# Early decay exponentials for two scan steps, staged in idle SBUF buffers

A Trainium2 kernel in raw Bass, reviewed for correctness before it was run.

## The reference

~~~python
import numpy as np
import jax
import jax.numpy as jnp
def _softmax(x, axis=-1):
    return jax.nn.softmax(x, axis=axis)
def _gelu(x):
    return jax.nn.gelu(x, approximate=True)
def _silu(x):
    return jax.nn.silu(x)
def _sigmoid(x):
    return jax.nn.sigmoid(x)
def _layernorm(x, axis=-1, eps=1e-05):
    m = jnp.mean(x, axis=axis, keepdims=True)
    v = jnp.var(x, axis=axis, keepdims=True)
    return (x - m) / jnp.sqrt(v + eps)
def _scatter_add(tgt, idx, src, axis=0):
    return tgt.at[idx].add(src)
def _segment_sum(src, seg, n):
    return jax.ops.segment_sum(src, seg, n)
kernel_name = 'mk_seq_postln_d1_jaxref_r4_e660eb'
def setup_inputs(seed: int=0):
    np.random.seed(seed)
    _w = jnp.asarray
    def _L0_attn_setup():
        import jax, jax.numpy as jnp
        import numpy as np
        import math
        EPS = 1e-05
        K = 4
        N = 16
        def _causal_depthwise_conv(x, w, b):
            c = x.shape[-1]
            y = jax.lax.conv_general_dilated(x, w, window_strides=(1,), padding=[(K - 1, 0)], dimension_numbers=('NWC', 'WIO', 'NWC'), feature_group_count=c)
            return y + b
        key = jax.random.key(seed)
        b, l, d = (1, 512, 256)
        di = 2 * d
        dt_rank = math.ceil(d / 16)
        ks = jax.random.split(key, 8)
        s = 0.02
        return {'x': jax.random.normal(ks[0], (b, l, d), jnp.float32), 'norm_scale': jnp.ones((d,), jnp.float32), 'w_in': jax.random.normal(ks[1], (d, 4 * d), jnp.float32) * s, 'conv_w': jax.random.normal(ks[2], (K, 1, di), jnp.float32) * 0.2, 'conv_b': jnp.zeros((di,), jnp.float32), 'A_log': jax.random.normal(ks[3], (di, N), jnp.float32) * 0.5, 'D': jax.random.normal(ks[4], (di,), jnp.float32) * 0.1, 'w_xproj': jax.random.normal(ks[5], (di, dt_rank + 2 * N), jnp.float32) * s, 'w_dt': jax.random.normal(ks[6], (dt_rank, di), jnp.float32) * s, 'b_dt': jnp.zeros((di,), jnp.float32), 'w_out': jax.random.normal(ks[7], (di, d), jnp.float32) * s}
    _L0_attn_in = _L0_attn_setup()
    def _L0_ffn_setup():
        import jax, jax.numpy as jnp
        import numpy as np
        D, H, O, E, TOPK = (256, 1024, 256, 8, 2)
        B, S = (4, 256)
        key = jax.random.key(seed)
        ks = jax.random.split(key, 12)
        std = 0.02
        return {'hidden_states': jax.random.normal(ks[0], (B, S, D), dtype=jnp.float32), 'norm_weight': jnp.ones((D,), dtype=jnp.float32), 'router_w': jax.random.normal(ks[1], (E, D), dtype=jnp.float32) * std, 'sw1': jax.random.normal(ks[2], (D, H), dtype=jnp.float32) * (1.0 / np.sqrt(D)), 'sb1': jnp.zeros((H,), dtype=jnp.float32), 'sw2': jax.random.normal(ks[3], (H, O), dtype=jnp.float32) * (1.0 / np.sqrt(H)), 'sb2': jnp.zeros((O,), dtype=jnp.float32), 'ew1': jax.random.normal(ks[4], (E, D, H), dtype=jnp.float32) * (1.0 / np.sqrt(D)), 'eb1': jnp.zeros((E, H), dtype=jnp.float32), 'ew2': jax.random.normal(ks[5], (E, H, O), dtype=jnp.float32) * (1.0 / np.sqrt(H)), 'eb2': jnp.zeros((E, O), dtype=jnp.float32)}
    _L0_ffn_in = _L0_ffn_setup()
    _d = {'L0_attn_x': _L0_attn_in['x'], 'L0_attn_norm_scale': _L0_attn_in['norm_scale'], 'L0_attn_w_in': _L0_attn_in['w_in'], 'L0_attn_conv_w': _L0_attn_in['conv_w'], 'L0_attn_conv_b': _L0_attn_in['conv_b'], 'L0_attn_A_log': _L0_attn_in['A_log'], 'L0_attn_D': _L0_attn_in['D'], 'L0_attn_w_xproj': _L0_attn_in['w_xproj'], 'L0_attn_w_dt': _L0_attn_in['w_dt'], 'L0_attn_b_dt': _L0_attn_in['b_dt'], 'L0_attn_w_out': _L0_attn_in['w_out'], 'L0_ffn_norm_weight': _L0_ffn_in['norm_weight'], 'L0_ffn_router_w': _L0_ffn_in['router_w'], 'L0_ffn_sw1': _L0_ffn_in['sw1'], 'L0_ffn_sb1': _L0_ffn_in['sb1'], 'L0_ffn_sw2': _L0_ffn_in['sw2'], 'L0_ffn_sb2': _L0_ffn_in['sb2'], 'L0_ffn_ew1': _L0_ffn_in['ew1'], 'L0_ffn_eb1': _L0_ffn_in['eb1'], 'L0_ffn_ew2': _L0_ffn_in['ew2'], 'L0_ffn_eb2': _L0_ffn_in['eb2']}
    _x0 = _d['L0_attn_x']
    _d['L0_attn_x'] = jax.random.normal(jax.random.fold_in(jax.random.key(seed), 1), (4, 1024, 256), dtype=_x0.dtype)
    del _x0
    return _d
def reference(L0_attn_x, L0_attn_norm_scale, L0_attn_w_in, L0_attn_conv_w, L0_attn_conv_b, L0_attn_A_log, L0_attn_D, L0_attn_w_xproj, L0_attn_w_dt, L0_attn_b_dt, L0_attn_w_out, L0_ffn_norm_weight, L0_ffn_router_w, L0_ffn_sw1, L0_ffn_sb1, L0_ffn_sw2, L0_ffn_sb2, L0_ffn_ew1, L0_ffn_eb1, L0_ffn_ew2, L0_ffn_eb2):
    def _L0_attn_ref(x, norm_scale, w_in, conv_w, conv_b, A_log, D, w_xproj, w_dt, b_dt, w_out):
        import jax, jax.numpy as jnp
        import numpy as np
        import math
        EPS = 1e-05
        K = 4
        N = 16
        def _causal_depthwise_conv(x, w, b):
            c = x.shape[-1]
            y = jax.lax.conv_general_dilated(x, w, window_strides=(1,), padding=[(K - 1, 0)], dimension_numbers=('NWC', 'WIO', 'NWC'), feature_group_count=c)
            return y + b
        dt_rank = w_dt.shape[0]
        h = x * jax.lax.rsqrt(jnp.mean(x * x, axis=-1, keepdims=True) + EPS) * norm_scale
        h = h @ w_in
        xs, res = jnp.split(h, 2, axis=-1)
        res = jax.nn.silu(res)
        xs = jax.nn.silu(_causal_depthwise_conv(xs, conv_w, conv_b))
        proj = xs @ w_xproj
        delta, B, C = jnp.split(proj, [dt_rank, dt_rank + N], axis=-1)
        delta = jax.nn.softplus(delta @ w_dt + b_dt)
        A = -jnp.exp(A_log)
        deltaA = jnp.exp(delta[..., None] * A)
        deltaBx = (delta * xs)[..., None] * B[:, :, None, :]
        def combine(e_i, e_j):
            a_i, b_i = e_i
            a_j, b_j = e_j
            return (a_i * a_j, a_j * b_i + b_j)
        _, ys = jax.lax.associative_scan(combine, (deltaA, deltaBx), axis=1)
        y = jnp.einsum('blcn,bln->blc', ys, C)
        out = (y + xs * D) * res
        return x + out @ w_out
    def _L0_ffn_ref(hidden_states, norm_weight, router_w, sw1, sb1, sw2, sb2, ew1, eb1, ew2, eb2):
        import jax, jax.numpy as jnp
        import numpy as np
        D, H, O, E, TOPK = (256, 1024, 256, 8, 2)
        B, S = (4, 256)
        b, s, d = hidden_states.shape
        var = jnp.mean(jnp.square(hidden_states), axis=-1, keepdims=True)
        normed = hidden_states * jax.lax.rsqrt(var + 1e-08) * norm_weight
        shared = jnp.maximum(normed @ sw1 + sb1, 0.0) @ sw2 + sb2
        flat = normed.reshape(-1, d)
        T = flat.shape[0]
        probs = jax.nn.sigmoid(flat @ router_w.T)
        scores, idx = jax.lax.top_k(probs, TOPK)
        w = scores / (jnp.sum(scores, axis=-1, keepdims=True) + 1e-06)
        comb = jnp.zeros((T, E), dtype=flat.dtype)
        comb = comb.at[jnp.arange(T)[:, None], idx].add(w)
        h = jnp.maximum(jnp.einsum('td,edh->teh', flat, ew1) + eb1[None, :, :], 0.0)
        eo = jnp.einsum('teh,eho->teo', h, ew2) + eb2[None, :, :]
        routed = jnp.einsum('teo,te->to', eo, comb)
        return shared + routed.reshape(b, s, -1)
    x = L0_attn_x
    x = _layernorm(x + _L0_attn_ref(x, L0_attn_norm_scale, L0_attn_w_in, L0_attn_conv_w, L0_attn_conv_b, L0_attn_A_log, L0_attn_D, L0_attn_w_xproj, L0_attn_w_dt, L0_attn_b_dt, L0_attn_w_out), axis=-1)
    x = _layernorm(x + _L0_ffn_ref(x, L0_ffn_norm_weight, L0_ffn_router_w, L0_ffn_sw1, L0_ffn_sb1, L0_ffn_sw2, L0_ffn_sb2, L0_ffn_ew1, L0_ffn_eb1, L0_ffn_ew2, L0_ffn_eb2), axis=-1)
    return x
_drawn_inputs = setup_inputs
def setup_inputs(seed=0):
    import zlib
    import numpy as np
    out = dict(_drawn_inputs(seed))
    spreads = {'L0_attn_norm_scale': (1.0, 0.6),
     'L0_attn_conv_b': (0.0, 0.8),
     'L0_attn_b_dt': (0.0, 0.8),
     'L0_ffn_norm_weight': (1.0, 0.2),
     'L0_ffn_sb1': (0.0, 0.1),
     'L0_ffn_sb2': (0.0, 0.1),
     'L0_ffn_eb1': (0.0, 0.1),
     'L0_ffn_eb2': (0.0, 0.1)}
    factors = {'L0_attn_w_in': 8.0,
     'L0_attn_conv_w': 8.0,
     'L0_attn_A_log': 8.0,
     'L0_attn_D': 8.0,
     'L0_attn_w_xproj': 8.0,
     'L0_attn_w_dt': 8.0,
     'L0_attn_w_out': 8.0}
    for name, (base, spread) in spreads.items():
        noise = np.random.default_rng([zlib.crc32(name.encode()), seed]).standard_normal(out[name].shape)
        drawn = base * np.exp(spread * noise) if base else spread * noise
        out[name] = jnp.asarray(drawn.astype(out[name].dtype))
    for name, factor in factors.items():
        out[name] = (out[name] * factor).astype(out[name].dtype)
    return out
~~~

## The kernel before

This version passed the check below.

Parts that the change does not touch are left out, as marked.

~~~python
from contextlib import ExitStack
import concourse.bass as bass
from concourse import mybir
ALU = mybir.AluOpType
ACT = mybir.ActivationFunctionType
F32 = mybir.dt.float32
I32 = mybir.dt.int32
U32 = mybir.dt.uint32
AX_X = mybir.AxisListType.X
ds = bass.ds
P = 128
TC = 512
NSUB = TC // P
class Chain:
    def __init__(self, eng, sem):
        self.eng, self.sem, self.before, self.n = eng, sem, 0, 0
    def start(self, before):
        self.before, self.n = before, 0
    def done(self, instruction):
        instruction.then_inc(self.sem, 1)
        self.n += 1
        return self
    def wait(self):
        self.eng.wait_ge(self.sem, self.before + self.n)
def build(nc, x, norm_scale, w_in, conv_w, conv_b, A_log, D_skip, w_xproj, w_dt, b_dt, w_out,
          norm_weight, router_w, sw1, sb1, sw2, sb2, ew1, eb1, ew2, eb2, out):
    NB, L, D = x.shape
    T = NB * L
    NT = T // TC
    HALVES = L // TC
    NSUBS = T // P
    DI = w_in.shape[1] // 2
    CH = DI // P
    N = A_log.shape[1]
    R = w_dt.shape[0]
    K = conv_w.shape[0]
    DC = D // P
    E, H = eb1.shape
    HC = H // P
    O = ew2.shape[2]
    TOPK = 2
    MC = 2 * CH
    NR = 4
    GJ = P // NR
    NF = N * GJ // P
    NG = N // NF
    NQ = CH * NF
    assert HALVES == 2 and D == O
    REGION = T + P
    NBLK = (TOPK * T + E * (P - 1)) // P
    SPARE = NBLK - TOPK * T // P
    ROWS = E * REGION + SPARE * P
    xt = x.rearrange("b l d -> (b l) d")
    ot = out.rearrange("b l d -> (b l) d")
    bc_dram = nc.dram_tensor("bc_dram", [2, 2 * N, TC], F32).ap()
    ud_dram = nc.dram_tensor("ud_dram", [2, CH, P, 2, TC], F32).ap()
    acc_dram = nc.dram_tensor("acc_dram", [T, O], F32).ap()
    ROW = D + 4
    rows_dram = nc.dram_tensor("rows_dram", [ROWS, ROW], F32).ap()
    CON = T + 2
    con_dram = nc.dram_tensor("con_dram", [TOPK * CON, O], F32).ap()
# ... lines 62 to 74 left out
    with ExitStack() as whole:
        def sem(name):
            return whole.enter_context(nc.semaphore(name))
        def alloc(ctx):
            return lambda name, shape, dt=F32: ctx.enter_context(nc.sbuf_tensor(name, shape, dt))
        sb = alloc(whole)
        big = sb("big", [P, E * HC * O])
        assert 2 * 2 * NR * TC + 4 * NR * TC == E * HC * O == NT * TOPK * NSUB * D and NSUBS * D == 2 * 2 * NR * TC
        ident = sb("ident", [P, P])
        vecs = sb("vecs", [P, NV])
# ... lines 85 to 100 left out
        SE = NSUB * E
# ... lines 102 to 124 left out
        psH = whole.enter_context(nc.psum_tensor("psH", [P, NR, TC], F32))
        psA = whole.enter_context(nc.psum_tensor("psA", [P, 2, TC], F32))
        psP = whole.enter_context(nc.psum_tensor("psP", [P, 2, TC], F32))
        psY, psS = psA[:, 0, :], psA[:, 1, :]
        def vec(name, i=0):
            a = vec_at[name] + i
            return vecs[:, a:a + 1]
        half = E * HC * O // 2
        rep = big[:, 0:half].rearrange("p (a w r t) -> p a w r t", a=2, w=2, r=NR)
        NX = 4
        X = big[:, half:].rearrange("p (n r t) -> p n r t", n=NX, r=NR)
# ... lines 136 to 150 left out
        gsum = sb("gsum", [P, GJ])
        A_q = sb("A_q", [P, CH, NR, NF])
        carry = sb("carry", [P, CH * NF, NR])
        rstd1 = sb("rstd1", [P, NSUBS])
        xr = sb("xr", [P, NSUB, D])
        xraw = sb("xraw", [P, 2, TC + K - 1])
        halo_s = sb("halo_s", [P, CH, K - 1])
        no_halo = sb("no_halo", [P, K - 1])
        xs = sb("xs", [P, 2, CH, TC])
        spe = sb("spe", [P, 2, TC])
        spr = sb("spr", [P, 2, TC])
        ud = sb("ud", [P, 2, 2, TC])
# ... lines 163 to 216 left out
        sp_pool = sem("sp_pool")
        u_ready = sem("u_ready")
        ud_out = [sem(f"ud_out{i}") for i in range(2)]
        rep_here = [sem(f"rep_here{i}") for i in range(2)]
        bx_ready = sem("bx_ready")
        dA_ready = sem("dA_ready")
        scan_done = sem("scan_done")
        carry_done = sem("carry_done")
        hc_ready = sem("hc_ready")
        y_acc = sem("y_acc")
        z_done = sem("z_done")
# ... lines 228 to 278 left out
        PE_STEPS = {0: ([("D", 2, 0)], [("D", 3, 0), ("N", 5, -2), ("U", 7, -2)]),
# ... lines 280 to 294 left out
        PE_FIRST = [("T", 0), ("T", 1), ("I", 0), ("I", 1), ("C", 0), ("I", 2), ("C", 1), ("I", 3), ("C", 2), ("C", 3),
                    ("X", 0), ("D", 0), ("D", 1)]
        LAST = ([("N", 5, NT - 2), ("O", 0, NT - 1), ("O", 1, NT - 1), ("U", 7, NT - 2), ("N", 6, NT - 2), ("N", 7, NT - 2)] +
                [(use, i, NT - 1) for use, i in [("R", 0), ("R", 1), ("L", 0), ("U", 0), ("U", 1), ("N", 0), ("P", 0)]] +
                [(use, i + d, NT - 1) for i in range(1, 7) for use, d in (("U", 1), ("N", 0))] + [("N", 7, NT - 1)])
        def pe_step(k, n):
            parts = tuple([(use, i, k + d) for use, i, d in part if 0 <= k + d < NT] for part in PE_STEPS[n])
            if k == 0 and n == 0:
                parts[1].extend([("I", CH, 0), ("I", CH + 1, 0)])
            if k == 0 and n == 1:
                parts = ([("I", CH + 2, 0)], [("I", CH + 3, 0)] + parts[0] + parts[1])
            if k >= NT:
                parts = ([], LAST if (k, n) == (NT, 0) else [])
            return parts
        ORDER = [(0, use) for use in PE_FIRST]
        for k in range(NT + 2):
            for n in range(NQ):
                for part in pe_step(k, n):
                    ORDER += [(t, (use, i)) for use, i, t in part if use != "N"]
        PLACE = {at: i for i, at in enumerate(ORDER)}
        USES = len(ORDER)
        assert len(PLACE) == USES
        def bank_of(k, use):
            return PLACE[k, use] % 2
        def pwait(eng, k, use):
            eng.wait_ge(p_full, PLACE[k, use] + 1)
            return psP[:, bank_of(k, use), :]
        def evacuated(eng, k, *uses):
            for use in uses:
                eng.wait_ge(p_free[bank_of(k, use)], PLACE[k, use] // 2 + 1)
        def products(Q, r):
            return Q * NR + r + 1
        def summed(Q):
            return Q + 1
        def settled(eng):
            eng.sem_inc(s_passed, 1)
        def after(eng, sem, count):
            if not isinstance(count, int) or count > 0:
                eng.wait_ge(sem, count)
        def stage1_over(eng):
            for i in range(2):
                eng.wait_ge(p_free[i], (USES + 1 - i) // 2)
        def stage3_over(eng):
            for i in range(2):
                eng.wait_ge(eo_out[i], 16 * ((NBLK + 1 - i) // 2))
        W1_DMAS = 4
        SETUP2 = 8
        PAIRS = HC // 2
        PER_HALF = PAIRS
        UPS = 2 * PAIRS
        SCATTERS = 16 * TOPK * NSUB
        @block.gpsimd
        def _(pool):
            nc.gpsimd.memset(ident[:], 0.0).then_inc(s_const, 1)
            pool.wait_ge(s_const, 1)
            nc.gpsimd.affine_select(out=ident[:], in_=ident[:], compare_op=ALU.not_equal, fill=1.0, base=0,
                                    pattern=[[-1, P]], channel_multiplier=1).then_inc(s_const, 1)
            nc.gpsimd.memset(tri[:], 1.0).then_inc(s_c2, 1)
            nc.gpsimd.memset(ones[:], 1.0).then_inc(s_c2, 1)
# ... lines 354 to 366 left out
            def input_chunk(k, c):
                g, j = k * CH + c, c % 2
                pool.wait_ge(sp_act, 6 * (g // 2) + 6)
                evacuated(pool, k, ("D", c))
                nc.gpsimd.tensor_tensor(spe[:, j], spe[:, j], ud[:, j, 0], ALU.subtract).then_inc(sp_pool, 1)
                nc.gpsimd.tensor_tensor(spr[:, j], spr[:, j], ud[:, j, 1], ALU.add).then_inc(sp_pool, 1)
                pool.wait_ge(sp_pool, 3 * g + 2)
                nc.gpsimd.tensor_tensor(ud[:, j, 0], spr[:, j], spe[:, j], ALU.add).then_inc(sp_pool, 1)
                pool.wait_ge(sp_pool, 3 * g + 3)
                pool.wait_ge(xs_ready, k + 1)
                nc.gpsimd.tensor_tensor(ud[:, j, 1], ud[:, j, 0], xs[:, k % 2, c], ALU.mult).then_inc(u_ready, 1)
            def input_step(k, q):
                c, f = q // NF, q % NF
                g, Q = k * CH + c, k * NQ + q
                if f == 0:
                    pool.wait_ge(rep_here[g % 2], 64 * (g // 2 + 1))
                if c == 0:
                    pool.wait_ge(b_here[f], 64 * (k + 1))
                if Q >= NX:
                    pool.wait_ge(y_acc, summed(Q - NX))
                nc.gpsimd.tensor_tensor(X[:, Q % NX], rep[:, g % 2, 1],
                                        B4[:, f:f + 1, :].broadcast_to([P, NR, TC]),
                                        ALU.mult).then_inc(bx_ready, 1)
            link = Chain(pool, p_link)
# ... lines 391 to 435 left out
            SCATTER_AT = {4: 0, 5: 1, 6: 2, 8: 3}
# ... lines 437 to 443 left out
            nc.gpsimd.tensor_tensor(rstd1[:, NSUB:], rstd1[:, NSUB:], less_half[:, NSUB:],
                                    ALU.pow).then_inc(s_rstd, 1)
            pool.wait_ge(u_ready, 1)
            pool.sem_inc(sp_pool, 3)
            input_chunk(0, 1)
            pool.wait_ge(rwT_full, 1)
            for k in range(NT):
                for q in range(NQ):
                    input_step(k, q)
                    if q in (4, 6):
                        input_chunk(k, q // 2)
                    if k >= 2 and q == 3:
                        place(k - 2)
                    if k >= 2 and q in SCATTER_AT:
                        scatter(k - 2, SCATTER_AT[q])
                    if k >= 1 and q == 7:
                        roots(k - 1)
                    if k >= 1 and q == 15:
                        choose(k - 1)
                    if q in (13, 14) and k + 1 < NT:
                        input_chunk(k + 1, q - 13)
            for k in (NT - 2, NT - 1):
# ... lines 466 to 468 left out
                if k == NT - 2:
                    pool.wait_ge(y_acc, NT * NQ)
                    nc.gpsimd.memset(zero[:], 0.0).then_inc(s_base, 1)
                    roots(NT - 1)
# ... lines 473 to 490 left out
        def _(sp):
# ... lines 492 to 507 left out
            def load_b(k, f):
                sp.wait_ge(bcw_done, 16 * (k + 1))
                after(sp, bx_ready, (k - 1) * NQ + NQ - NF + f + 1)
                for i in range(NG):
                    row = i * NF + f
                    sp.dma_start(B4[i * GJ:(i + 1) * GJ, f, :],
                                 bc_dram[k % 2][row:row + 1, :].broadcast_to([GJ, TC])).then_inc(b_here[f], 16)
            def load_c(k, f):
                sp.wait_ge(bcw_done, 16 * (k + 1))
                if k:
                    sp.wait_ge(hc_ready, products(k * NQ - NF + f, NR - 1))
                for i in range(NG):
                    row = N + i * NF + f
                    sp.dma_start(C4[i * GJ:(i + 1) * GJ, f, :],
                                 bc_dram[k % 2][row:row + 1, :].broadcast_to([GJ, TC])).then_inc(c_here[f], 16)
            def store_ud(k, c):
                sp.wait_ge(u_ready, k * CH + c + 1)
                sp.dma_start(ud_dram[k % 2, c], ud[:, c % 2]).then_inc(ud_out[c % 2], 16)
            def load_rep(k, c):
                g = k * CH + c
                sp.wait_ge(ud_out[c % 2], 16 * (g // 2 + 1))
                after(sp, bx_ready, (g - 2) * NF + NF)
                after(sp, dA_ready, ((g - 2) * NF + NF) * NR)
                src = ud_dram[k % 2, c].rearrange("(r j) w t -> j w r t", j=GJ)
                for i in range(NG):
                    sp.dma_start(rep[i * GJ:(i + 1) * GJ, g % 2], src).then_inc(rep_here[g % 2], 16)
            def rows_of(k):
                return x_rows[:, k * NSUB:(k + 1) * NSUB, :]
            def load_xr(k):
                pwait(sp, k - 1, ("T", DC - 1))
                sp.dma_start(xr[:], rows_of(k)).then_inc(xr_here, 16)
            def load_x(k):
                if k >= 2:
                    sp.wait_ge(scattered, SCATTERS * (k - 1))
                    sp.wait_ge(acc_done, 4 * (k - 1))
                sp.dma_start(xrow[:, k % 2, :, 0:D], rows_of(k)).then_inc(x_here[k % 2], 16)
            def store_acc(k, h):
                sp.wait_ge(acc_done, 4 * k + 2 * h + 2)
                to = acc_dram[k * TC + h * 2 * P:k * TC + (h + 1) * 2 * P, :]
                sp.dma_start(to.rearrange("(s p) d -> p s d", p=P), ob[:]).then_inc(acc_out, 16)
            load_xr(1)
            store_bc(0)
            for f in range(NF):
                load_b(0, f)
            store_ud(0, 0)
            sp.wait_ge(s_bn, NSUBS - NSUB)
            load_rep(0, 0)
            load_c(0, 0)
            store_ud(0, 1)
            for f in range(1, NF):
                load_c(0, f)
            load_rep(0, 1)
            sp.dma_start(sw1_s[:], sw1.rearrange("(c p) n -> p c n", p=P)).then_inc(s_w2, 16)
            sp.dma_start(sw2_s[:], sw2.rearrange("(c p) n -> p c n", p=P)).then_inc(s_w2, 16)
            sp.dma_start(sb2_s[:], sb2.rearrange("(a n) -> a n", a=1)).then_inc(s_w2, 16)
            for k in range(NT):
                if k:
                    load_rep(k, 1)
                if k + 2 < NT:
                    load_xr(k + 2)
                store_ud(k, 2)
                if k >= 2:
                    store_acc(k - 2, 1)
                load_rep(k, 2)
                store_ud(k, 3)
                load_x(k)
                load_rep(k, 3)
                if k + 1 < NT:
                    store_bc(k + 1)
                    load_b(k + 1, 0)
                    store_ud(k + 1, 0)
                    load_rep(k + 1, 0)
                    load_b(k + 1, 1)
                    load_c(k + 1, 0)
                    store_ud(k + 1, 1)
                    load_b(k + 1, 2)
                    load_c(k + 1, 1)
                    load_b(k + 1, 3)
                    load_c(k + 1, 2)
                if k:
                    store_acc(k - 1, 0)
                if k + 1 < NT:
                    load_c(k + 1, 3)
            sp.wait_ge(y_acc, NT * NQ)
            for e in range(E):
                sp.dma_start(ew2_s[:, e], ew2[e].rearrange("(c p) n -> p c n", p=P)).then_inc(s_w3, 16)
            sp.dma_start(eb2_s[:], eb2.rearrange("(a e) n -> a e n", a=1).broadcast_to([P, E, O])).then_inc(s_eb2, 16)
            store_acc(NT - 2, 1)
            sp.wait_ge(s_base, 1)
            for i in range(SPARE):
                spare = slice(E * REGION + i * P, E * REGION + (i + 1) * P)
# ... lines 599 to 601 left out
            def load_up(i, par):
                e = sp.value_load(block_exp[0:1, ds(i, 1)], min_val=0, max_val=E - 1)
                after(sp, A_done, i * 2 - 2 if not isinstance(i, int) or i >= 2 else 0)
                sp.dma_start(ew1_s[:, par:par + 1], up_rows[:, ds(e, 1)]).then_inc(up_here[par], 16)
            for i in range(2):
# ... lines 607 to 655 left out
        def _(act):
# ... lines 657 to 667 left out
            def norm_row(k, s):
# ... lines 669 to 671 left out
                at = k * NSUB + s
                ins = nc.scalar.activation(xr[:, s, :], xr[:, s, :], ACT.Copy, scale=rstd1[:, at:at + 1])
                if s == NSUB - 1:
                    ins.then_inc(xr_ready, 1)
            def read_rows(k, d):
                read(k, ("T", d), xnT[:, d, :], ACT.Copy, scale=vec("norm_scale", d))
            def read_in(k, m):
                if m >= CH:
                    read(k, ("I", m), res[:, k % 2, m - CH, :], ACT.Copy)
                    return
                half = k % HALVES
                if m >= 2:
                    pwait(act, k, ("C", m - 2))
# ... lines 685 to 695 left out
            def read_conv(k, c):
                if c == 0 and k >= 2:
                    act.wait_ge(u_ready, (k - 1) * CH)
                    act.wait_ge(y_acc, (k - 1) * NQ)
                read(k, ("C", c), xs[:, k % 2, c, :], ACT.Identity, bias=vec("conv_b", c))
            def log_and_exp():
# ... lines 702 to 714 left out
            def dt_abs(k, c):
                g, j = k * CH + c, c % 2
                after(act, u_ready, g - 1)
                src = pwait(act, k, ("D", c))
                nc.scalar.activation(spe[:, j], src, ACT.Abs, bias=vec("b_dt", c)).then_inc(sp_act, 1)
            def dt_relu(k, c):
                read(k, ("D", c), spr[:, c % 2], ACT.Relu, bias=vec("b_dt", c))
            def dt_exp(k, h):
                act.wait_ge(sp_act, 6 * (2 * k + h) + 2)
                nc.scalar.activation(spe[:], spe[:], ACT.Exp, scale=-1.0).then_inc(sp_act, 1)
            def dt_ln(k, h):
                act.wait_ge(sp_act, 6 * (2 * k + h) + 3)
                for j in range(2):
                    after(act, ud_out[j], 16 * (2 * k + h))
                nc.scalar.activation(ud[:, :, 1], spe[:], ACT.Ln, bias=1.0).then_inc(sp_act, 1)
            def dt_one_plus(k, h):
                nc.scalar.activation(ud[:, :, 0], spe[:], ACT.Copy, bias=1.0).then_inc(sp_act, 1)
            def dt_less_one(k, h):
                act.wait_ge(sp_act, 6 * (2 * k + h) + 5)
# ... lines 734 to 748 left out
            def read_logits(k):
                src = pwait(act, k, ("L", 0))[:, 0:SE]
                nc.scalar.activation(pk[:, 0:SE], src, ACT.Exp, scale=-1.0).then_inc(p_free[bank_of(k, ("L", 0))], 1)
            def one_more(k):
                evacuated(act, k, ("L", 0))
# ... lines 754 to 766 left out
            ACT_STEPS = {(0, 2): [(dt_in, 0, 2)], (0, 3): [(relu_up, -2, 6)],
                         (1, 0): [(dt_in, 0, 3)], (1, 2): [(relu_up, -2, 7)],
                         (2, 0): [(read_rows, 1, 0), (dt_exp, 0, 1)], (2, 1): [(read_rows, 1, 1), (dt_ln, 0, 1)],
                         (2, 2): [(dt_one_plus, 0, 1)], (2, 3): [(dt_less_one, 0, 1)],
                         (3, 1): [(silu_gate, 0)],
                         (4, 0): [(read_in, 1, 0)], (4, 2): [(read_in, 1, 1)], (4, 3): [(read_in, 1, 4)],
                         (5, 1): [(read_conv, 1, 0)], (5, 2): [(read_in, 1, 2)], (5, 3): [(read_in, 1, 5)],
                         (6, 1): [(read_conv, 1, 1)], (6, 2): [(read_in, 1, 3)], (6, 3): [(read_in, 1, 6)],
                         (7, 1): [(read_conv, 1, 2)], (7, 2): [(read_in, 1, 7)],
                         (8, 0): [(read_conv, 1, 3)], (8, 1): [(silu_xs, 1)],
                         (9, 1): [(normalize, -1, 0)], (9, 2): [(read_proj, 1)], (9, 3): [(normalize, -1, 1)],
                         (10, 0): [(dt_in, 1, 0)], (10, 1): [(dt_in, 1, 1)],
                         (10, 2): [(read_nT, -1, 0)], (10, 3): [(read_nT, -1, 1)],
                         (11, 0): [(dt_exp, 1, 0)], (11, 1): [(read_logits, -1), (dt_ln, 1, 0)],
                         (11, 2): [(one_more, -1), (dt_one_plus, 1, 0)], (11, 3): [(dt_less_one, 1, 0), (relu_up, -1, 0)],
                         (12, 0): [(relu_up, -1, 1)], (13, 0): [(relu_up, -1, 2)], (13, 2): [(relu_up, -1, 3)],
                         (0, 1): [(read_slots, -2)], (14, 2): [(relu_up, -1, 4)],
                         (15, 0): [(norm_row, 2, 0)], (15, 1): [(norm_row, 2, 1)],
                         (15, 2): [(norm_row, 2, 2), (relu_up, -1, 5)], (15, 3): [(norm_row, 2, 3)]}
            GATES_0 = {(1, 1): [(read_in, 0, 4)], (1, 2): [(read_in, 0, 5)], (1, 3): [(read_in, 0, 6)],
                       (2, 0): [(read_in, 0, 7)]}
            def parts(k, at):
                for part, d, *which in (GATES_0.get(at, []) if k == 0 else []) + ACT_STEPS.get(at, []):
                    if 0 <= k + d < NT:
                        part(k + d, *which)
            def keep_state(Q, r):
                k, q = Q // NQ, Q % NQ
                if Q >= 0 and k % HALVES == 0:
                    last = psH[:, r, TC - 1:TC]
                    nc.scalar.activation(carry[:, q, r:r + 1], last, ACT.Copy).then_inc(carry_done, 1)
                    act.wait_ge(carry_done, (k // HALVES) * NQ * NR + q * NR + r + 1)
            def decay(k, q, r):
                c, f = q // NF, q % NF
                g, Q = k * CH + c, k * NQ + q
                if f == 0 and r == 0:
                    act.wait_ge(rep_here[g % 2], 64 * (g // 2 + 1))
                if Q:
                    act.wait_ge(hc_ready, products(Q - 1, r))
                keep_state(Q - 1, r)
                nc.scalar.activation(psH[:, r, :], rep[:, g % 2, 0, r, :], ACT.Exp,
                                     scale=A_q[:, c, r, f:f + 1]).then_inc(dA_ready, 1)
            for d in range(DC):
                read_rows(0, d)
            act.wait_ge(s_A, 16 * NG)
            nc.scalar.activation(A_q[:], A_q[:], ACT.Exp).then_inc(s_neg, 1)
            read_in(0, 0)
            read_in(0, 1)
            for c in range(CH):
                read_conv(0, c)
                if c + 2 < CH:
                    read_in(0, c + 2)
                evacuated(act, 0, ("C", c))
                nc.scalar.activation(xs[:, 0, c], xs[:, 0, c], ACT.Silu).then_inc(s_xs0 if c < CH - 1 else xs_ready, 1)
            log_and_exp()
            read_proj(0)
            dt_in(0, 0)
            dt_in(0, 1)
            dt_exp(0, 0)
            act.wait_ge(sp_act, 3)
            nc.scalar.activation(ud[:, 0, 1], spe[:, 0], ACT.Ln, bias=1.0).then_inc(s_first, 1)
            nc.scalar.activation(ud[:, 0, 0], spe[:, 0], ACT.Copy, bias=1.0).then_inc(s_first, 1)
            act.wait_ge(s_first, 2)
            nc.scalar.activation(ud[:, 0, 0], ud[:, 0, 0], ACT.Copy, bias=-1.0).then_inc(s_first, 1)
            nc.scalar.activation(ud[:, 1, 1], spe[:, 1], ACT.Ln, bias=1.0).then_inc(sp_act, 1)
            nc.scalar.activation(ud[:, 1, 0], spe[:, 1], ACT.Copy, bias=1.0).then_inc(sp_act, 1)
            act.wait_ge(sp_act, 5)
            nc.scalar.activation(ud[:, 1, 0], ud[:, 1, 0], ACT.Copy, bias=-1.0).then_inc(sp_act, 1)
            act.wait_ge(rwT_full, 1)
            nc.scalar.activation(rwT[:], psS[:, 0:DC * E].rearrange("p (c e) -> p c e", c=DC),
                                 ACT.Copy).then_inc(rwT_ready, 1)
            for s in range(NSUB):
                norm_row(1, s)
            act.wait_ge(s_neg, 2)
            for k in range(NT):
                for q in range(NQ):
                    for r in range(NR):
                        decay(k, q, r)
                        parts(k, (q, r))
            read_slots(NT - 2)
            relu_up(NT - 2, 6)
            relu_up(NT - 2, 7)
            normalize(NT - 1, 0)
            normalize(NT - 1, 1)
            read_nT(NT - 1, 0)
            read_nT(NT - 1, 1)
            read_logits(NT - 1)
            one_more(NT - 1)
            relu_up(NT - 1, 0)
            relu_up(NT - 1, 1)
            read_slots(NT - 1)
            for i in range(2, UPS):
                relu_up(NT - 1, i)
            def scale_rows(i, par):
                act.wait_ge(T_done, i + 1)
                for d in range(DC):
                    ins = nc.scalar.activation(nTb[:, par, d, :], psP[:, 0, d * P:(d + 1) * P], ACT.Copy,
                                               scale=vec("norm_weight", d))
                ins.then_inc(nTb_ready, 1)
            def relu(i, par):
                for a in range(2):
                    part = hT[:, par, a * (HC // 2):(a + 1) * (HC // 2), :]
                    act.wait_ge(hb_ready, i * 2 + (a + 1))
                    nc.scalar.activation(part, part, ACT.Relu).then_inc(hr_ready, 1)
# ... lines 870 to 905 left out
        def _(dve):
# ... lines 907 to 912 left out
            for s in range(NSUB):
                ins = nc.vector.tensor_scalar(xr[:, s, :], x0[:, s, :], rstd1[:, s:s + 1], None, ALU.mult)
            ins.then_inc(xr_ready, 1)
            dve.wait_ge(s_vecs, 1)
# ... lines 917 to 924 left out
            for t in range(NSUB, NSUBS):
                nc.vector.bn_aggr(out=mv1[:, t, :], in_=st1[:, t, :]).then_inc(s_bn, 1)
            later = rstd1[:, NSUB:]
            dve.wait_ge(s_bn, 2 * (NSUBS - NSUB))
            nc.vector.tensor_tensor(later, mv1[:, NSUB:, 0], mv1[:, NSUB:, 0], ALU.mult).then_inc(s_bn, 1)
            dve.wait_ge(s_bn, 2 * (NSUBS - NSUB) + 1)
            nc.vector.tensor_tensor(later, later, mv1[:, NSUB:, 1], ALU.add).then_inc(s_bn, 1)
            dve.wait_ge(s_bn, 2 * (NSUBS - NSUB) + 2)
            nc.vector.tensor_scalar(later, later, 1e-5, None, ALU.add).then_inc(s_ms, 1)
            dve.wait_ge(s_neg, 1)
            nc.vector.tensor_scalar(A_q[:], A_q[:], -1.0, None, ALU.mult).then_inc(s_neg, 1)
            dve.wait_ge(s_first, 3)
            nc.vector.tensor_tensor(spe[:, 0], spe[:, 0], ud[:, 0, 0], ALU.subtract).then_inc(s_u0, 1)
            nc.vector.tensor_tensor(spr[:, 0], spr[:, 0], ud[:, 0, 1], ALU.add).then_inc(s_u0, 1)
            dve.wait_ge(s_u0, 2)
            nc.vector.tensor_tensor(ud[:, 0, 0], spr[:, 0], spe[:, 0], ALU.add).then_inc(s_u0, 1)
            dve.wait_ge(s_u0, 3)
            dve.wait_ge(xs_ready, 1)
            nc.vector.tensor_tensor(ud[:, 0, 1], ud[:, 0, 0], xs[:, 0, 0], ALU.mult).then_inc(u_ready, 1)
            def scan(k, q, r):
                Q = k * NQ + q
                if r == 0:
                    dve.wait_ge(bx_ready, Q + 1)
                    if k % HALVES:
                        dve.wait_ge(carry_done, (k // HALVES) * NQ * NR + (q + 1) * NR)
                dve.wait_ge(dA_ready, Q * NR + r + 1)
                start = carry[:, q, r:r + 1] if k % HALVES else 0.0
                nc.vector.tensor_tensor_scan(psH[:, r, :], psH[:, r, :], X[:, Q % NX, r, :], start,
                                             ALU.mult, ALU.add).then_inc(scan_done, 1)
            def output_step(Q, r):
                f = Q % NF
                if Q % NQ < NF:
                    dve.wait_ge(c_here[f], 64 * (Q // NQ + 1))
                dve.wait_ge(scan_done, Q * NR + r + 1)
                nc.vector.tensor_tensor(X[:, Q % NX, r, :], psH[:, r, :], C4[:, f, :],
                                        ALU.mult).then_inc(hc_ready, 1)
            def gate(k, c):
                g = k * CH + c
                dve.wait_ge(y_acc, (g + 1) * NF)
                if c == 0:
                    dve.wait_ge(res_ready, k + 1)
                nc.vector.tensor_tensor(res[:, k % 2, c, :], psY, res[:, k % 2, c, :], ALU.mult).then_inc(z_done, 1)
            link = Chain(dve, d_link)
            def residual(k, j):
                src = pwait(dve, k, ("O", j)).rearrange("p (s d) -> p s d", s=2)
                if j == 0:
                    dve.wait_ge(x_here[k % 2], 16 * (k // 2 + 1))
                rows = xrow[:, k % 2, 2 * j:2 * j + 2, 0:D]
                ins = nc.vector.scalar_tensor_tensor(out=rows, in0=rows, scalar=2.0, in1=src, op0=ALU.mult, op1=ALU.add)
                ins.then_inc(p_free[bank_of(k, ("O", j))], 1)
            def stats(k, s):
                if s % 2 == 0:
                    evacuated(dve, k, ("O", s // 2))
                link.done(nc.vector.bn_stats(out=st6[:, s, :], in_=xrow[:, k % 2, s, 0:D]))
# ... lines 979 to 1004 left out
            DVE_STEPS = {(0, 3): [(gate, -1, 3)], (4, 3): [(gate, 0, 0)], (8, 3): [(gate, 0, 1)], (12, 3): [(gate, 0, 2)],
# ... lines 1006 to 1015 left out
            for k in range(NT):
                for q in range(NQ):
                    scan(k, q, 0)
                    if k or q:
                        output_step(k * NQ + q - 1, 3)
                    parts(k, (q, 0))
                    for r in range(1, NR):
                        scan(k, q, r)
                        output_step(k * NQ + q, r - 1)
                        parts(k, (q, r))
            output_step(NT * NQ - 1, 3)
            gate(NT - 1, CH - 1)
            for j in range(2):
# ... lines 1029 to 1063 left out
            def add_b1(i, par):
                e = dve.value_load(block_exp[0:1, ds(i, 1)], min_val=0, max_val=E - 1)
                for a in range(2):
                    dve.wait_ge(A_done, i * 2 + (a + 1))
                    bias = vecs[:, ds(e * HC + (vec_at["eb1"] + a * (HC // 2)), HC // 2)]
                    nc.vector.tensor_tensor(hT[:, par, a * (HC // 2):(a + 1) * (HC // 2), :],
                                            psH[:, 2 * par + a, :].rearrange("p (c t) -> p c t", t=P),
                                            bias.unsqueeze(2).broadcast_to([P, HC // 2, P]),
                                            ALU.add).then_inc(hb_ready, 1)
            def hold_meta(i, par, turn):
                dve.wait_ge(xb_here[par], turn * 16 + 16)
                if not isinstance(i, int) or i >= 2:
                    dve.wait_ge(m_link, i * 2 - 2)
                nc.vector.tensor_copy(mt[:, par, :], xb[:, par, D:D + 4]).then_inc(meta_done, 1)
# ... lines 1078 to 1139 left out
        def _(pe):
# ... lines 1141 to 1144 left out
            def fill(k, use):
                i = bank_of(k, use)
                after(pe, p_free[i], PLACE[k, use] // 2)
                return psP[:, i, :]
            def transposes(k, d):
                pe.wait_ge(xr_ready, k + 1)
                dst = fill(k, ("T", d))
                for s in range(NSUB):
                    ins = nc.tensor.transpose(dst[:, s * P:(s + 1) * P], xr[:, s, d * P:(d + 1) * P], ident[:])
                ins.then_inc(p_full, 1)
            def in_proj(k, m):
# ... lines 1156 to 1219 left out
            def up(k, i):
                dst = fill(k, ("U", i))
                h = i // PER_HALF
                if k == 0 and i == 0:
                    pe.wait_ge(s_w2, 3 * 16)
                for j in range(2):
# ... lines 1226 to 1230 left out
            def down(k, i):
# ... lines 1232 to 1239 left out
                for j in range(2):
                    for t in range(2):
                        ins = nc.tensor.matmul(psS[:, t * O:(t + 1) * O], hT2[:, i % 2, j, t * P:(t + 1) * P],
                                               sw2_s[:, 2 * p + j, :], start=False,
                                               stop=(p == PER_HALF - 1 and j == 1), skip_group_check=True)
                ins.then_inc(o_done, 1)
            def skip(k, c):
# ... lines 1247 to 1251 left out
            def add_state(Q):
                g, f = Q // NF, Q % NF
                if f == 0:
                    skip(g // CH, g % CH)
                for r in range(NR):
                    pe.wait_ge(hc_ready, products(Q, r))
                    ins = nc.tensor.matmul(psY[r * GJ:(r + 1) * GJ, :], gsum[:], X[:, Q % NX, r, :],
                                           start=False, stop=(f == NF - 1), skip_group_check=True)
                ins.then_inc(y_acc, 1)
# ... lines 1261 to 1270 left out
            WORK = {"T": transposes, "I": in_proj, "C": conv, "X": x_proj, "D": dt_proj, "O": out_proj,
# ... lines 1272 to 1282 left out
            for k in range(NT + 2):
                for n in range(NQ):
                    first, rest = pe_step(k, n)
                    Q = k * NQ + n
                    work(first)
                    if k < NT or (k == NT and n == 0):
                        if Q:
                            add_state(Q - 1)
# ... lines 1291 to 1301 left out
            def expert_up(i, par, turn):
                pe.wait_ge(nTb_ready, i + 1)
                pe.wait_ge(up_here[par], turn * 16 + 16)
                for a in range(2):
                    if not isinstance(i, int) or i >= 2:
                        pe.wait_ge(hb_ready, i * 2 + (a - 3))
                    for j in range(HC // 2):
                        m = a * (HC // 2) + j
                        for d in range(DC):
                            ins = nc.tensor.matmul(psH[:, 2 * par + a, j * P:(j + 1) * P],
                                                   ew1_s[:, par, d, m * P:(m + 1) * P], nTb[:, par, d, :],
                                                   start=(d == 0), stop=(d == DC - 1))
# ... lines 1314 to 1341 left out
_INS = ['x', 'norm_scale', 'w_in', 'conv_w', 'conv_b', 'A_log', 'D', 'w_xproj', 'w_dt', 'b_dt', 'w_out']
_FFN = ['norm_weight', 'router_w', 'sw1', 'sb1', 'sw2', 'sb2', 'ew1', 'eb1', 'ew2', 'eb2']
def kernel(**inputs):
# ... lines 1345 to 1350 left out
    for name in ['L0_attn_' + n for n in _INS] + ['L0_ffn_' + n for n in _FFN]:
        a = _np.ascontiguousarray(inputs[name])
        arrays[f"in_{name}_dram"] = a
        args.append(nc.dram_tensor(f"in_{name}_dram", a.shape, _mybir.dt.from_np(a.dtype), kind="ExternalInput").ap())
    shape = inputs['L0_attn_x'].shape
    args.append(nc.dram_tensor("out_0_dram", shape, _mybir.dt.float32, kind="ExternalOutput").ap())
    build(nc, *args)
    r = _run(nc, [arrays], core_ids=[0])
    return r.results[0]["out_0_dram"]
~~~

## The change

In two of the sixteen steps of a chunk, steps 3 and 8, the Scalar engine computes the last two decay factors directly after that of row 1. They go into SBUF buffers idle at that moment, `xr` for step 3 and `spe` for step 8, so they need not wait until the previous step's states in `psH` have been consumed. The Vector engine's scan reads the decay from that buffer and still writes its states to `psH`. The carry copies and the reload of `xr` get waits that follow the new order.

~~~diff
--- before.py
+++ after.py
@@ -323,8 +323,17 @@
             for use in uses:
                 eng.wait_ge(p_free[bank_of(k, use)], PLACE[k, use] // 2 + 1)
         def products(Q, r):
             return Q * NR + r + 1
+        AHEAD = (3, 8)
+        def ahead(q, r):
+            return q in AHEAD and r >= 2
+        def decay_of(q, r):
+            if not ahead(q, r):
+                return psH[:, r, :]
+            if q == 8:
+                return spe[:, r - 2]
+            return xr[:, 2 * (r - 2):2 * (r - 1), :].rearrange("p s d -> p (s d)")
         def summed(Q):
             return Q + 1
         def settled(eng):
             eng.sem_inc(s_passed, 1)
@@ -534,8 +543,10 @@
             def rows_of(k):
                 return x_rows[:, k * NSUB:(k + 1) * NSUB, :]
             def load_xr(k):
                 pwait(sp, k - 1, ("T", DC - 1))
+                if k >= 2:
+                    sp.wait_ge(scan_done, ((k - 2) * NQ + 3) * NR + NR)
                 sp.dma_start(xr[:], rows_of(k)).then_inc(xr_here, 16)
             def load_x(k):
                 if k >= 2:
                     sp.wait_ge(scattered, SCATTERS * (k - 1))
@@ -562,14 +573,14 @@
             sp.dma_start(sb2_s[:], sb2.rearrange("(a n) -> a n", a=1)).then_inc(s_w2, 16)
             for k in range(NT):
                 if k:
                     load_rep(k, 1)
-                if k + 2 < NT:
-                    load_xr(k + 2)
                 store_ud(k, 2)
                 if k >= 2:
                     store_acc(k - 2, 1)
                 load_rep(k, 2)
+                if k + 2 < NT:
+                    load_xr(k + 2)
                 store_ud(k, 3)
                 load_x(k)
                 load_rep(k, 3)
                 if k + 1 < NT:
@@ -791,20 +802,24 @@
                         part(k + d, *which)
             def keep_state(Q, r):
                 k, q = Q // NQ, Q % NQ
                 if Q >= 0 and k % HALVES == 0:
+                    act.wait_ge(scan_done, Q * NR + r + 1)
                     last = psH[:, r, TC - 1:TC]
                     nc.scalar.activation(carry[:, q, r:r + 1], last, ACT.Copy).then_inc(carry_done, 1)
                     act.wait_ge(carry_done, (k // HALVES) * NQ * NR + q * NR + r + 1)
             def decay(k, q, r):
                 c, f = q // NF, q % NF
                 g, Q = k * CH + c, k * NQ + q
                 if f == 0 and r == 0:
                     act.wait_ge(rep_here[g % 2], 64 * (g // 2 + 1))
-                if Q:
-                    act.wait_ge(hc_ready, products(Q - 1, r))
-                keep_state(Q - 1, r)
-                nc.scalar.activation(psH[:, r, :], rep[:, g % 2, 0, r, :], ACT.Exp,
+                if not ahead(q, r):
+                    if Q:
+                        act.wait_ge(hc_ready, products(Q - 1, r))
+                    keep_state(Q - 1, r)
+                elif q == 8 and r == 2:
+                    act.wait_ge(u_ready, (k + 1) * CH)
+                nc.scalar.activation(decay_of(q, r), rep[:, g % 2, 0, r, :], ACT.Exp,
                                      scale=A_q[:, c, r, f:f + 1]).then_inc(dA_ready, 1)
             for d in range(DC):
                 read_rows(0, d)
             act.wait_ge(s_A, 16 * NG)
@@ -839,9 +854,15 @@
             act.wait_ge(s_neg, 2)
             for k in range(NT):
                 for q in range(NQ):
                     for r in range(NR):
-                        decay(k, q, r)
+                        if not ahead(q, r):
+                            decay(k, q, r)
+                        if q in AHEAD and r == 1:
+                            for later in range(2, NR):
+                                decay(k, q, later)
+                            for later in range(2, NR):
+                                keep_state(k * NQ + q - 1, later)
                         parts(k, (q, r))
             read_slots(NT - 2)
             relu_up(NT - 2, 6)
             relu_up(NT - 2, 7)
@@ -947,10 +968,12 @@
                     dve.wait_ge(bx_ready, Q + 1)
                     if k % HALVES:
                         dve.wait_ge(carry_done, (k // HALVES) * NQ * NR + (q + 1) * NR)
                 dve.wait_ge(dA_ready, Q * NR + r + 1)
+                if ahead(q, r) and k % HALVES == 0:
+                    dve.wait_ge(carry_done, (k // HALVES) * NQ * NR + (q - 1) * NR + r + 1)
                 start = carry[:, q, r:r + 1] if k % HALVES else 0.0
-                nc.vector.tensor_tensor_scan(psH[:, r, :], psH[:, r, :], X[:, Q % NX, r, :], start,
+                nc.vector.tensor_tensor_scan(psH[:, r, :], decay_of(q, r), X[:, Q % NX, r, :], start,
                                              ALU.mult, ALU.add).then_inc(scan_done, 1)
             def output_step(Q, r):
                 f = Q % NF
                 if Q % NQ < NF:
~~~

## The check

The check is the build for the chip, then a run in the instruction-level simulator with its race detector on. The run must end, and the outputs must be finite and agree with the reference within bounds. The ways it can end:

A. it passes
B. a data race: two accesses to the same memory (SBUF, PSUM or DRAM) that nothing orders, a PSUM bank conflict among them
C. a semaphore race: a wait that different increments can meet, or an increment or clear that is not ordered with a wait and can change what the wait sees
D. deadlock or hang: instructions wait on each other for ever, whether the build finds the cycle, the simulator stops, or the run times out
E. NaN or inf turns up in an output or on the way
F. wrong values: finite, but they differ from the reference by more than the check allows
G. a read of memory that was never written or still holds another tile's data, or an access out of bounds
H. the build refuses the kernel: no space, an operand or instruction that the hardware rules do not allow, or a check of the builder such as low-precision accumulation
I. the chip stops the program with an error

## The review, before the run

**Shapes and numerics.** `xr` is [128, 4, 256] fp32. Slices 0:2 and 2:4 flatten to 512 = TC columns, and `spe[:, r - 2]` is also 512 fp32. Values are unchanged. The scan now takes two SBUF inputs, both starting at partition 0. Safe.

**`xr`, step 3.** PE transposes of chunk k+1 are its last readers. ACT runs `read_rows` for both T uses at (2,0) and (2,1), so it has waited for them before the step-3 decays. DVE reads behind `dA_ready`. The reload waits for `scan_done >= ((k-2)*NQ+3)*NR+NR`, which is exactly scan (k-2, 3, 3). The last two chunks have no reload. There the next write follows `hc_ready` waits that cover the earlier scans. Safe.

**`spe`, step 8.** Pool's last use is `input_chunk(k, 3)`. `act.wait_ge(u_ready, (k + 1) * CH)` covers it, and Pool waits for its own reads before that increment. The next writer is `dt_abs(k+1, 0)` at (10,0). It comes after `decay(k, 9, 2)` and `decay(k, 9, 3)`, whose `hc_ready` waits cover both step-8 scans. Safe.

**Counts.** `dA_ready` still rises in order (q,0), (q,1), (q,2), (q,3). `carry_done` keeps its order too. For q=3, r=2, even k, the scan waits for base + 2·4 + 3 = base + 11, the increment of `keep_state(2, 2)`. Correct.

**Deadlock.** The moved `load_xr` follows `load_rep(k, 2)`. Scan (k,3,3) needs only loads queued earlier. The `u_ready` wait depends on Pool step 6, which needs `y_acc` of step 2. `keep_state` waits for scans whose decays were issued in the previous step. No cycle found.

**`psH`, DVE against itself.** Scan (Q,2) overwrites bank 2 after `output_step(Q-1, 2)` read it. Between them, `output_step(Q, 0)` waits for scan (Q,0), which was issued after that read. Row 3 is covered in the same way by `output_step(Q, 1)`. Safe, given in-order completion on the engine.

**`psH`, ACT against DVE: the doubtful place.** Each `psH[:, r, :]` is 512 fp32, one whole bank over all partitions. Before, every `keep_state(Q-1, r)` followed `act.wait_ge(hc_ready, products(Q - 1, r))`, so ACT touched the bank only after DVE's product had left it.

The ahead path drops that wait. `keep_state` then has only `act.wait_ge(scan_done, Q * NR + r + 1)`. DVE's next access to the bank is the read in `output_step(Q-1, r)`, and nothing orders it with ACT's read of `psH[:, r, TC - 1:TC]`. The new `carry_done` wait protects the later scan write, not this product. ACT's latest `hc_ready` wait is `products(Q-1, 1)`, which precedes both products in question.

Take output (2,1) ending at 0 and about 0.6 µs per 512-column instruction. DVE runs scan (2,3), output (2,2), scan (3,0), then output (2,3) at about 2.0 to 2.6 µs if no other part intervenes. ACT runs decays (3,1), (3,2), (3,3), then the row-2 copy, then the row-3 copy at about 2.1 to 2.3 µs. The row-3 copy falls inside DVE's read of bank 3. This can recur at q=3 and q=8 of every even chunk. Odd chunks keep no state and are clean.

The data itself is not at risk in an ordinary memory model, since both accesses are reads. But the Trainium skill's page "PSUM — Partial Sum Buffer" says that two engines on one bank and quadrant collide even when both only read. A detector that tests only pairs with a write would let this through. No line closes it, so it deserves the least trust. Waiting for `hc_ready` of the same product before the copy would close it.

**Not visible.** Omitted lines might use `xr` or `spe` elsewhere; nothing shown suggests it.

A 0.41, B 0.47, C 0.02, D 0.04, E 0.01, F 0.02, G 0.01, H 0.01, I 0.01

Forecast: B.

## The result

The version failed with a data race.

~~~text
PsumBankConflict: PSUM bank conflict (core 0): Activation READ(psH) and the earlier DVE READ(psH) both use PSUM bank 2, partitions 0-31, and nothing orders them: the earlier instruction is DVE instruction #114 and engine Activation is only synchronized with DVE instructions through #112. Two engines may not access one 2048-byte PSUM bank within the same 32-partition quadrant at the same time, reads included and whether or not their bytes overlap (here partitions 0-127 on DVE and 0-127 on Activation): the bank is one single-ported RAM per partition and the hardware does not arbitrate. On trn2 the NEFF runs to completion and NRT reports TRAINIUM_NC_ERROR_TYPE_PSUM_COLLISION (NRT_EXEC_COMPLETED_WITH_ERR, code 1004), a colliding read can return corrupted data and a colliding Activation or DVE write is mostly dropped; measured for every pairing of a PE write, an Activation read or write and a DVE read or write in one block, clean across quadrants and across banks. Order the two with a semaphore wait, or put them on different banks. (neuron-cc's scheduler fences such pairs, in a pass concourse does not run; Tile serializes the accesses to each PSUM bank.)
Prior Instruction I-5847 : DVE TensorTensor wait:S[scan_done]>=11 out=[dt.float32@big_set+13312:[[16384, 128], [1, 512]]] in=[dt.float32@psH_set+1024:[[2048, 128], [1, 512]], dt.float32@C4_set+1024:[[2048, 128], [1, 512]]] op=AluOpType.mult  update:S[hc_ready]++1
Current Instruction I-2678 : ACT Activation wait:S[scan_done]>=11 out=[dt.float32@carry_set+10:[[64, 128], [1, 1]]] in=[dt.float32@psH_set+1535:[[2048, 128], [1, 1]], 0, 1, 0] func=ActivationFunctionType.Copy  update:S[carry_done]++1
~~~

## The repair

A later version passed the same check. Against the failing version:

~~~diff
--- before.py
+++ after.py
@@ -797,19 +797,19 @@
             GATES_0 = {(1, 1): [(read_in, 0, 4)], (1, 2): [(read_in, 0, 5)], (1, 3): [(read_in, 0, 6)],
                        (2, 0): [(read_in, 0, 7)]}
             def parts(k, at):
                 for part, d, *which in (GATES_0.get(at, []) if k == 0 else []) + ACT_STEPS.get(at, []):
                     if 0 <= k + d < NT:
                         part(k + d, *which)
             def keep_state(Q, r):
                 k, q = Q // NQ, Q % NQ
                 if Q >= 0 and k % HALVES == 0:
-                    act.wait_ge(scan_done, Q * NR + r + 1)
+                    act.wait_ge(hc_ready, products(Q, r))
                     last = psH[:, r, TC - 1:TC]
                     nc.scalar.activation(carry[:, q, r:r + 1], last, ACT.Copy).then_inc(carry_done, 1)
                     act.wait_ge(carry_done, (k // HALVES) * NQ * NR + q * NR + r + 1)
             def decay(k, q, r):
                 c, f = q // NF, q % NF
                 g, Q = k * CH + c, k * NQ + q
                 if f == 0 and r == 0:
                     act.wait_ge(rep_here[g % 2], 64 * (g // 2 + 1))
                 if not ahead(q, r):
@@ -854,21 +854,22 @@
             act.wait_ge(s_neg, 2)
             for k in range(NT):
                 for q in range(NQ):
                     for r in range(NR):
                         if not ahead(q, r):
                             decay(k, q, r)
                         if q in AHEAD and r == 1:
                             for later in range(2, NR):
                                 decay(k, q, later)
-                            for later in range(2, NR):
-                                keep_state(k * NQ + q - 1, later)
+                            keep_state(k * NQ + q - 1, 2)
                         parts(k, (q, r))
+                        if q in AHEAD and r == 1:
+                            keep_state(k * NQ + q - 1, 3)
             read_slots(NT - 2)
             relu_up(NT - 2, 6)
             relu_up(NT - 2, 7)
             normalize(NT - 1, 0)
             normalize(NT - 1, 1)
             read_nT(NT - 1, 0)
             read_nT(NT - 1, 1)
             read_logits(NT - 1)
             one_more(NT - 1)
~~~

## Which parts matter

Each of these was run through the same check:

- only the part of the repair at lines 806 to 806 (from `act.wait_ge(scan_done, Q * NR + r + 1)`) of the failing version: passed the check
- only the part of the repair at lines 863 to 866 (from `for later in range(2, NR):`) of the failing version: failed with a data race, as before

## Why

The fault is in `keep_state`, on the path that the change adds for the ahead rows. The copy of the last state is guarded only by `act.wait_ge(scan_done, Q * NR + r + 1)`. That proves the scan wrote the bank. It says nothing about the product that Vector then reads from the same bank in `output_step`.

Before the change, `decay` ran `act.wait_ge(hc_ready, products(Q - 1, r))` immediately before `keep_state(Q - 1, r)` at every step but the very first, which has no state to keep. So the copy came after Vector's product. The change puts that wait under `if not ahead(q, r):` and calls `keep_state(k * NQ + q - 1, later)` without it.

The message can be counted out.
- The Activation instruction writes `carry_set+10`. Since `carry[:, q, r]` lies at 4q + r, this is q = 2, r = 2.
- It reads `psH_set+1535` = 2·512 + 511, the last column of bank 2. Its wait of 11 is 2·4 + 2 + 1. So it is `keep_state(2, 2)`, issued in chunk 0, step 3.
- The DVE instruction writes `big_set+13312`. `X` starts at 8192, and 8192 + 2·2048 + 2·512 = 13312, so Q % NX = 2 and r = 2. It reads `C4_set+1024`, which is f = 2, and its wait for `scan_done` at 11 gives Q = 2. So it is `output_step(2, 2)`.

Scalar's last `hc_ready` wait before the copy is in `decay(0, 3, 1)`, at `products(2, 1)` = 10. That covers `output_step(2, 1)`. The next two decays are ahead ones and take no `hc_ready` wait.

Vector issues `output_step(2, 1)`, `scan(0, 2, 3)`, `output_step(2, 2)`. These fit #112, #113 and #114 if no part from the omitted table sits between them. `output_step(2, 2)` would raise `hc_ready` to 11, and nothing on Scalar waits for 11 before the copy. Both instructions wait for `scan_done` at 11, so the same scan meets both waits and neither instruction waits for the other.

The new `carry_done` wait in `scan` orders the copy with the next scan of the bank, not with this product.

Line 806 removes the fault: `act.wait_ge(hc_ready, products(Q, r))`. For Q = 2, r = 2 this is 11, the increment of `output_step(2, 2)` itself, which in turn waited for the scan. Vector's read is then complete before Scalar's begins. This is a real ordering, not a silenced check. It sits inside `keep_state`, so it covers both rows at q = 3 and q = 8 in every even chunk. On the ordinary path it repeats a wait already made. Run alone, it passed.

It closes no cycle. `output_step(Q, 2)` stands before `scan` of the next step's row 0 in Vector's order, and `output_step(Q, 3)` directly after it. Both precede the scans of rows 2 and 3 that wait for these copies' `carry_done`.

The move of the row 3 copy behind `parts(k, (q, r))` is not part of the cure. Run alone, it failed with a data race as before. In the code it lets Scalar do that step's part before waiting for `output_step(Q, 3)`. What it gains in time is not shown.

The tool stopped at the first pair. That row 3 and step 8 were unordered too follows from the same lines, not from a message. The evidence does not say whether the two reads overlapped in simulated time, since the message only says that nothing orders them.

## On a chip

Yes, if the two reads overlap in time: by the Trainium skill's page "PSUM — Partial Sum Buffer", reads by two engines on one bank and quadrant collide on trn2, the run ends with status 1004, and colliding reads can return wrong data. Here that could spoil the product for `y` or the carry into the next chunk. This rests on the skill page and the tool message; no chip run is shown, nor how often the overlap would occur.

## The review in hindsight

The forecast was right. The deciding step was asking which `hc_ready` value Scalar had last waited for: "ACT's latest `hc_ready` wait is `products(Q-1, 1)`, which precedes both products in question." The closing suggestion, to wait for `hc_ready` of the same product before the copy, is line 806 of the repair.

One step was not needed for the forecast: the review then estimated an overlap by time and concluded that "The row-3 copy falls inside DVE's read of bank 3". Nothing in the result confirms or refutes that timing. By that same estimate the row 2 product is over before the row 2 copy starts, yet row 2 is the pair reported. The detector asks whether a wait orders the two accesses, so the durations were not needed. The counting already covered the row 2 pair, 10 waited for against 11 required, and that pair comes first in program order.

The 0.41 left on A came from doubt whether two reads would be reported. The skill page that the review cites says that reads against reads collide.

## What to carry to other kernels

When a wait is skipped so that an instruction can run early, list everything that came after that wait and relied on it, not only the instruction being moved. For a PSUM bank, a reader must be ordered with other engines' readers in the same 32-partition quadrant as well as with the writer: a wait on the producer's semaphore is not enough while another engine consumes the same bank and quadrant. Compare the semaphore value last waited for with the value to which the other engine's access raises it; if it is lower, that wait does not order the pair, whatever the estimated timing says, and another wait that does, in either direction, has to be found.
